# Adjacency-masked attention and layer normalisation by seven-product block matrix multiplication

A Trainium2 kernel in raw Bass, and a series of changes to it. Each change is traced through the code, then its result is given.

The kernel multiplies `wq` and `wk` into one matrix, then for each batch forms Y, the scores S masked by `adj`, V and the output rows, which are layer-normalised and stored. The Y, S and V products are built from seven block products each, and every operand is split into a high part, made by ACT, and a low part, made mostly by DVE, so that PE runs three matmuls per pair. Pool makes several block sums, a few low parts, some masks and the powers, while SP issues the DMAs. The engines run separate queues ordered by counting semaphores such as `a_hi_made`, `a_split`, `y_done` and `s_done`, with waits computed from places in fixed order tuples. The first batch also prepares the weight pieces in `aw`; later batches run in a `Fori` loop, and the last one is written out separately.

## The inputs

The reference program's inputs, by name, type and shape:

~~~text
x: float32 [16, 1024, 512]
adj: float32 [1024, 1024]
L0_gnn_Wq: float32 [512, 512]
L0_gnn_Wk: float32 [512, 512]
L0_gnn_Wv: float32 [512, 512]
~~~

## The kernel

This version passes the check below. Parts that the changes do not touch are left out, as marked.

~~~python
from contextlib import ExitStack
import concourse.bass as bass
from concourse import mybir
F32 = mybir.dt.float32
BF16 = mybir.dt.bfloat16
F32R = mybir.dt.float32r
ALU = mybir.AluOpType
ACT = mybir.ActivationFunctionType
AX = mybir.AxisListType
P = 128
BANK = 512
DMA = 16
EPS = 1e-5
X11, X12, X22, S1, S2, S3, S4 = range(7)
B11, B21, B22, T1, T2, T3, T4 = range(7)
LEFT = {1: X11, 2: X12, 3: S4, 4: X22, 5: S1, 6: S2, 7: S3}
RIGHT = {1: B11, 2: B21, 3: B22, 4: T4, 5: T1, 6: T2, 7: T3}
Y_ROUNDS = (1, 5, 2, 6, 4, 7, 3)
S_ROUNDS = (1, 6, 2, 7, 5, 4, 3)
V_ROUNDS = (1, 6, 2, 7, 5, 4, 3)
X_PIECES = (X11, X22, S1, X12, S2, S3, S4)
X_SUMS = (S1, S2, S3, S4)
def adjacency_attention_layernorm(nc, x, xT, adj, wq, wk, wvT, a_kept, w_kept, out):
    B, N, D = x.shape
    KD = D // P
    MT = N // P
    HALVES = N // BANK
    Q = 32
    HT = MT // 2
    assert D == BANK and HALVES == 2 and KD == 4 and MT == 8
    Y_COUNT = 14
    S_COUNT = 28
    V_COUNT = 14
    IDLE_PRODUCTS = 11
    COPIES = (P // Q) ** 2
    SQRING = 2
    CRING = 3
    RRING = 4
    with ExitStack() as ctx:
        def sb(name, shape, dt):
            return ctx.enter_context(nc.sbuf_tensor(name, shape, dt))
        def sem(name):
            return ctx.enter_context(nc.semaphore(name))
# ... lines 44 to 62 left out
        banks = ctx.enter_context(nc.psum_tensor("banks", [P, 8, BANK], F32))
# ... lines 64 to 150 left out
        def raw_block(n, d):
            return x_raw[:, 2 * d:2 * d + 2, n * BANK:(n + 1) * BANK]
# ... lines 153 to 157 left out
        X_IN_TILE = {0: (X11, X22), 1: (S1,), 2: (X12,), 3: (S2,), 4: (S3,), 5: (S4,)}
        first_raw_of = dict(raw_of)
        first_raw_of.update({S1: rel[:, 2:4, BANK:N], S2: rel[:, HT:HT + 2, 0:BANK]})
        def c11(i):
            return rel[:, i, 0:BANK]
        def c12(i):
            return rel[:, i, BANK:N]
        def c21(i):
            return rel[:, HT + i, 0:BANK]
        def c22(i):
            return rel[:, HT + i, BANK:N]
# ... lines 169 to 171 left out
        def adj_of(m, half):
            return scr[:, adj_slot[m], half * BANK:(half + 1) * BANK]
# ... lines 174 to 181 left out
        def v_block(whole, m_half, e_half, i):
            first = HT * m_half + 2 * i
            return whole[:, first:first + 2, e_half * 2 * P:(e_half + 1) * 2 * P]
        V_BLOCKS = ((0, 0), (1, 1), (1, 0), (0, 1))
        def pair_of(ap):
            return ap.rearrange("p (m e) -> p m e", m=2)
        def y_count(b, k, j):
            return b * Y_COUNT + (2 * Y_ROUNDS.index(k) + j + 1)
        def s_count(b, k, i):
            return b * S_COUNT + (14 * (i // 2) + 2 * S_ROUNDS.index(k) + i % 2 + 1)
        def v_count(b, k, i):
            return b * V_COUNT + (2 * V_ROUNDS.index(k) + i + 1)
# ... lines 194 to 202 left out
        ADDED = len(added_order)
        SQUARES = len(square_order)
# ... lines 205 to 210 left out
        def staged(first):
            return yv[:, first * BANK:(first + KD) * BANK].rearrange("p (i n) -> p i n", n=BANK)
        wq_hi, wq_lo, wk_hi, wk_lo = (staged(first) for first in (0, 8, 12, 22))
        wv_raw = res
        def wv_block(d, e):
            return wv_raw[:, 2 * d:2 * d + 2, e * 2 * P:(e + 1) * 2 * P]
        def wv_sum_block(i):
            return v_raw[:, i, :].rearrange("p (d e) -> p d e", d=2)
        wv_raw_of = {B11: wv_block(0, 0), B21: wv_block(1, 0), B22: wv_block(1, 1),
                     T1: wv_sum_block(0), T2: wv_sum_block(1), T3: wv_sum_block(2), T4: wv_sum_block(3)}
        WV_PIECES = (B11, B21, B22, T1, T3, T2, T4)
        WV_SUMS = (T1, T3, T2, T4)
        def w_v(w):
            return w.rearrange("(k p) d -> p k d", p=P)
        zeros = w_stage[:, KD, :].bitcast(BF16)
        A_BANK = 4
        def a_block(d, e):
            return banks[:, A_BANK + 2 * d:A_BANK + 2 * d + 2, e * 2 * P:(e + 1) * 2 * P]
        def a_sum_block(i):
            return a_sums[:, i, :].rearrange("p (d e) -> p d e", d=2)
        a12_raw = wk_raw[:, 1, :].rearrange("p (d e) -> p d e", d=2)
        a_raw_of = {B11: a_block(0, 0), B21: a_block(1, 0), B22: a_block(1, 1),
                    T1: a_sum_block(0), T2: a_sum_block(1), T3: a_sum_block(2), T4: a_sum_block(3)}
        A_PIECES = (B11, T1, B21, T2, T4, B22)
        A_SUMS = (T1, T2, T3, T4)
        A_HI = (B11, T1, B21, B22, T2, T4, T3)
        a_place = {q: i + 1 for i, q in enumerate(A_PIECES)}
        a_hi_place = {q: i + 1 for i, q in enumerate(A_HI)}
        a_sum_place = {q: i + 1 for i, q in enumerate(A_SUMS)}
        def cols(i):
            return slice(i * P, (i + 1) * P)
        block = ctx.enter_context(nc.Block())
        @block.sync
        def _(sp):
            def load_adj(m):
                sp.dma_start(scr[:, adj_slot[m], :], adj_v[:, m, :]).then_inc(adj_loaded[m], DMA)
            def load_x(b, halves=(1, 0)):
                for n in halves:
                    rows = slice(n * BANK, (n + 1) * BANK)
                    sp.dma_start(x_raw[:, :, rows], xT_v[b, :, :, rows]).then_inc(x_loaded[n], DMA)
            def load_res(b, t):
                sp.dma_start(res[:, t % RRING, :], x_v[b, :, t, :]).then_inc(res_loaded[t % RRING], DMA)
            for k in range(KD):
                sp.dma_start(wq_raw[:, k, :], w_v(wq)[:, k, :]).then_inc(wqk_loaded[k], DMA)
                sp.dma_start(wk_raw[:, k, :], w_v(wk)[:, k, :]).then_inc(wqk_loaded[k], DMA)
            load_x(0, (0, 1))
            for h in range(2):
                sp.dma_start(wv_raw[:, 2 * h:2 * h + 2, :], w_v(wvT)[:, 2 * h:2 * h + 2, :]).then_inc(wv_loaded, DMA)
            load_adj(2)
            load_adj(3)
            def store(b, t):
                sp.wait_ge(normed, b * MT + (t + 1))
                sp.dma_start(out_v[b, :, t, :], res[:, t % RRING, :]).then_inc(out_stored[t % RRING], DMA)
            def wait_stored(b, t):
                sp.wait_ge(out_stored[t % RRING], b * (2 * DMA) + (t // RRING + 1) * DMA)
            def batch(b, first, last):
                sp.wait_ge(x_split, b * 7 + 7)
                for m in (0, 1, 4, 5):
                    load_adj(m)
                if first:
                    sp.wait_ge(a_split, len(A_PIECES))
                    sp.wait_ge(a_t3_split, 1)
                    sp.dma_start(a_kept, aw[:, :].bitcast(F32)).then_inc(a_stored, DMA)
                    sp.wait_ge(w_loaded, DMA)
                    sp.dma_start(w_kept, aw[:, :].bitcast(F32)).then_inc(w_stored, DMA)
                    for t in range(RRING):
                        load_res(0, t)
                else:
                    sp.wait_ge(y_done, b * Y_COUNT + Y_COUNT)
                    sp.dma_start(aw[:, :].bitcast(F32), w_kept).then_inc(w_loaded, DMA)
                sp.wait_ge(s_m12, b * HT + 1)
                load_adj(6)
                sp.wait_ge(s_m12, b * HT + 2)
                load_adj(7)
                if not last:
                    sp.wait_ge(s_m21, b * HT + HT)
                    sp.wait_ge(s_m22, b * HT + HT)
                    load_x(b + 1)
                    sp.wait_ge(s_m12, b * HT + HT)
                    load_adj(2)
                    load_adj(3)
                    sp.wait_ge(v_done, b * V_COUNT + V_COUNT)
                    if first:
                        sp.wait_ge(a_stored, DMA)
                        sp.wait_ge(w_stored, DMA)
                    sp.dma_start(aw[:, :].bitcast(F32), a_kept).then_inc(a_loaded, DMA)
                for t in range(MT):
                    store(b, t)
                    if t > 0:
                        wait_stored(b, t - 1)
                        if t - 1 < RRING:
                            load_res(b, t - 1 + RRING)
                        elif not last:
                            load_res(b + 1, t - 1 - RRING)
                wait_stored(b, MT - 1)
                if not last:
                    load_res(b + 1, MT - 1 - RRING)
            batch(0, True, False)
            with sp.Fori(1, B - 1) as b:
                batch(b, False, False)
            batch(B - 1, False, True)
        @block.tensor
        def _(pe):
            def product(bank_ap, pairs, first, ready=None):
                on = not first
                for i, ((l_hi, l_lo), (r_hi, r_lo)) in enumerate(pairs):
                    if ready:
                        pe.wait_ge(*ready[i])
                    pe.matmul(bank_ap, l_hi, r_hi, start=first and i == 0, stop=False, skip_group_check=on)
                    pe.matmul(bank_ap, l_hi, r_lo, start=False, stop=False, skip_group_check=on)
                    mm = pe.matmul(bank_ap, l_lo, r_hi, start=False, stop=i == len(pairs) - 1, skip_group_check=on)
                return mm
            pe.wait_ge(zeros_set, 1)
            for i in range(IDLE_PRODUCTS):
                pe.matmul(bank[0], zeros[:, 0:P], zeros[:, 0:BANK], start=True, stop=True)
            for ks, js in (((0, 1), range(KD)), ((2, 3), (0, 1)), ((2, 3), (2, 3))):
                for k in ks:
                    pe.wait_ge(w_hi_made, 2 * k + 2)
                    for j in js:
                        pe.matmul(bank[A_BANK + j], wq_hi[:, k, cols(j)], wk_hi[:, k, :], start=(k == 0), stop=False,
                                  skip_group_check=True)
                    pe.wait_ge(w_split, 2 * k + 1)
                    for j in js:
                        pe.matmul(bank[A_BANK + j], wq_lo[:, k, cols(j)], wk_hi[:, k, :], start=False, stop=False,
                                  skip_group_check=True)
                    pe.wait_ge(w_split, 2 * k + 2)
                    for j in js:
                        mm = pe.matmul(bank[A_BANK + j], wq_hi[:, k, cols(j)], wk_lo[:, k, :], start=False,
                                       stop=(k == KD - 1), skip_group_check=True)
                        if k == KD - 1:
                            mm.then_inc(a_done, 1)
            def y_products(b):
                pe.wait_ge(a_loaded, b * DMA + DMA)
                for k in Y_ROUNDS:
                    left, right = LEFT[k], RIGHT[k]
                    pe.wait_ge(x_split, b * 7 + x_place[left])
                    if right == T3:
                        pe.wait_ge(a_t3_split, 1)
                    else:
                        pe.wait_ge(a_split, a_place[right])
                    if k == 6:
                        pe.wait_ge(a_sum, a_sum_place[T1])
                    for j in range(2):
                        if k == 1:
                            pe.wait_ge(o_taken, b * MT + (0 + j + 1))
                        if k == 5:
                            pe.wait_ge(o_taken, b * MT + (2 + j + 1))
                        if k == 6:
                            pe.wait_ge(o_taken, b * MT + (4 + j + 1))
                        if k == 2:
                            pe.wait_ge(y_p1, b * 2 + (j + 1))
                        if k == 4:
                            pe.wait_ge(y_w, b * 2 + (j + 1))
                        if k == 7:
                            pe.wait_ge(y_q, b * 2 + (j + 1))
                        if k == 3:
                            pe.wait_ge(y_c11, b * 2 + (j + 1))
                            pe.wait_ge(y_split[B11], b * 2 + (j + 1))
                        product(y_bank[y_into[k]][j],
                                [((a_hi[:, right, d, cols(j)], a_lo[:, right, d, cols(j)]),
                                  (x_hi[:, left, d, :], x_lo[:, left, d, :])) for d in range(2)],
                                k in (1, 5, 6, 3)).then_inc(y_done, 1)
            def s_products(b, pair):
                for k in S_ROUNDS:
                    left, right = LEFT[k], RIGHT[k]
                    if pair == 0:
                        pe.wait_ge(y_split[right], b * 2 + 2)
                    for i in (2 * pair, 2 * pair + 1):
# ... lines 379 to 387 left out
                        if k == 5 and pair == 0:
                            pe.wait_ge(y_split[T3], b * 2 + (j + 1))
                        if k == 5 and pair == 1:
                            pe.wait_ge(s_c21, b * HT + (j + 1))
# ... lines 392 to 403 left out
            def v_products(b):
                pe.wait_ge(w_loaded, b * DMA + DMA)
                for k in V_ROUNDS:
                    left, right = LEFT[k], RIGHT[k]
                    for i in range(2):
# ... lines 409 to 423 left out
                        for h in range(2):
                            rows = cols(2 * i + h)
                            mm = product(into[:, h, :],
                                         [((x_hi[:, left, d, rows], x_lo[:, left, d, rows]),
                                           (wv_hi[:, right, d, :], wv_lo[:, right, d, :])) for d in range(2)],
                                         k in (1, 6, 5) and h == 0)
                        mm.then_inc(v_done, 1)
            def outputs(b):
                v_order = (4, 5, 6, 7, 0, 1, 2, 3)
                for t in range(MT):
# ... lines 434 to 440 left out
                    product(bank[t],
                            [((chunk_hi[c][:, m, :], chunk_lo[c][:, m, :]), (v_hi[:, m, :], v_lo[:, m, :]))
                             for m in v_order], True, ready).then_inc(o_done, 1)
            def batch(b):
                y_products(b)
                s_products(b, 0)
                s_products(b, 1)
                v_products(b)
                outputs(b)
# ... lines 450 to 452 left out
        def _(act):
            def x_piece(b, q, first=False):
                if q == X22:
                    act.wait_ge(x_loaded[1], b * DMA + DMA)
                elif q in (X11, X12):
                    act.wait_ge(x_loaded[0], b * DMA + DMA)
                elif first:
                    act.wait_ge(first_sum[q], 1)
                else:
                    act.wait_ge(x_sum, b * 4 + x_sum_place[q])
                raw = first_raw_of[q] if first else raw_of[q]
                act.activation(x_hi[:, q, :, :], raw, ACT.Copy).then_inc(x_hi_made, 1)
            for k in range(KD):
                act.wait_ge(wqk_loaded[k], 2 * DMA)
                act.activation(wq_hi[:, k, :], wq_raw[:, k, :], ACT.Copy).then_inc(w_hi_made, 1)
                act.activation(wk_hi[:, k, :], wk_raw[:, k, :], ACT.Copy).then_inc(w_hi_made, 1)
            def wv_hi_piece(i):
                q = WV_PIECES[i]
                if q in WV_SUMS:
                    act.wait_ge(wv_sum, WV_SUMS.index(q) + 1)
                else:
                    act.wait_ge(wv_loaded, 2 * DMA)
                act.wait_ge(a_stored, DMA)
                act.wait_ge(y_done, Y_COUNT)
                act.activation(wv_hi[:, q, :, :], wv_raw_of[q], ACT.Copy).then_inc(wv_hi_made, 1)
            def a_hi_piece(q):
                if q in A_SUMS:
                    act.wait_ge(a_sum, a_sum_place[q])
                else:
                    act.wait_ge(a_done, 2 if q == B11 else KD)
                act.activation(a_hi[:, q, :, :], a_raw_of[q], ACT.Copy).then_inc(a_hi_made, 1)
            x_piece(0, X11, True)
            a_hi_piece(B11)
            act.activation(a12_raw, a_block(0, 1), ACT.Copy).then_inc(a12_copied, 1)
            x_piece(0, X22, True)
            a_hi_piece(T1)
            x_piece(0, S1, True)
            x_piece(0, X12, True)
            for q in (B21, B22):
                a_hi_piece(q)
            def y_hi_piece(b, q, j, source):
                act.activation(y_hi[:, q, j, :], source, ACT.Copy).then_inc(y_hi_made[q], 1)
            def y_first(b):
                for j in range(2):
                    act.wait_ge(y_done, y_count(b, 1, j))
                    act.activation(y_p1_raw[j], y_bank["a"][j], ACT.Copy).then_inc(y_p1, 1)
            def y_blocks(b, first):
                for j in range(2):
                    act.wait_ge(y_done, y_count(b, 2, j))
                    act.activation(y_c11_raw[j], y_bank["a"][j], ACT.Copy).then_inc(y_c11, 1)
                    y_hi_piece(b, B11, j, y_bank["a"][j])
                if first:
                    a_hi_piece(T4)
                    a_hi_piece(T3)
                    x_piece(b, S3, True)
                    x_piece(b, S4, True)
                for j in range(2):
                    act.wait_ge(y_done, y_count(b, 4, j))
                    y_hi_piece(b, T3, j, y_bank["b"][j])
                for j in range(2):
                    act.wait_ge(y_t2, b * 2 + (j + 1))
                    y_hi_piece(b, T2, j, y_t2_raw[j])
                for j in range(2):
                    act.wait_ge(y_c22, b * 2 + (j + 1))
                    y_hi_piece(b, B22, j, y_b22_raw[j])
                for j in range(2):
                    act.wait_ge(y_c12, b * 2 + (j + 1))
                    y_hi_piece(b, B21, j, y_b21_raw[j])
            def y_t1_block(b, j):
                act.wait_ge(y_t1, b * 2 + (j + 1))
                y_hi_piece(b, T1, j, y_t1_raw[j])
            def y_last_block(b):
                for j in range(2):
                    act.wait_ge(y_t4, b * 2 + (j + 1))
                    y_hi_piece(b, T4, j, y_t4_raw[j])
            def s_copy(b, i):
                act.wait_ge(s_done, s_count(b, 1, i))
                act.activation(c21(i), s_bank[i // 2]["a"][i % 2], ACT.Copy).then_inc(s_p1, 1)
            def square(b, name, i):
                act.wait_ge(masked_sem[name], b * HT + (i + 1))
                if (name, i) in firsts:
                    act.wait_ge(blocks_turned, b * HALVES + (half_of[name] + 1))
                    target = square_sum[:, half_of[name], :]
                else:
                    n = added_order.index((name, i))
                    act.wait_ge(square_added, b * ADDED + (n + 1))
                    target = squares[:, n % SQRING, :]
                act.activation(target, block_of[name](i), ACT.Square).then_inc(squared, 1)
            def chunk(b, t):
                if t < CRING:
                    act.wait_ge(s_done, b * S_COUNT + S_COUNT)
                    for masked in (s_m11, s_m22, s_m21, s_m12):
                        act.wait_ge(masked, b * HT + HT)
                else:
                    act.wait_ge(o_done, b * MT + (t - CRING + 1))
                act.activation(chunk_hi[t % CRING], rel[:, :, cols(t)], ACT.Copy).then_inc(chunk_hi_made, 1)
            def place_quads(b, half):
                act.wait_ge(blocks_summed, b + 1)
                for to in (2 * half, 2 * half + 1):
                    for of in range(P // Q):
                        act.activation(quad_sums[Q * to:Q * (to + 1), :, of], block_sums[Q * of:Q * (of + 1), to::P // Q],
                                       ACT.Copy).then_inc(quads_placed, 1)
            def v_copy(b, i):
                act.wait_ge(v_done, v_count(b, 1, i))
                act.activation(v_p1_raw[i], v_bank["a"][i], ACT.Copy).then_inc(v_p1, 1)
# ... lines 558 to 571 left out
            def batch(b, first, last):
                if not first:
                    y_first(b)
                y_blocks(b, first)
                s_copy(b, 0)
                y_t1_block(b, 0)
                s_copy(b, 1)
                y_t1_block(b, 1)
                y_last_block(b)
                for name, i in square_order[0:4]:
                    square(b, name, i)
                if first:
                    for i in range(7):
                        wv_hi_piece(i)
                for name, i in square_order[4:6]:
                    square(b, name, i)
                s_copy(b, 2)
                s_copy(b, 3)
                for name, i in square_order[6:SQUARES - 1]:
                    square(b, name, i)
                v_copy(b, 0)
                square(b, *square_order[SQUARES - 1])
                v_copy(b, 1)
                chunk(b, 0)
                v_hi_piece(b, (0, 0), 0)
                chunk(b, 1)
                v_hi_piece(b, (0, 0), 1)
                chunk(b, 2)
                place_quads(b, 0)
                for i in range(2):
                    v_hi_piece(b, (1, 1), i)
                place_quads(b, 1)
                for block in V_BLOCKS[2:]:
                    for i in range(2):
                        v_hi_piece(b, block, i)
                if not last:
                    for q in X_IN_TILE[0]:
                        x_piece(b + 1, q)
                for t in range(MT):
                    if t + CRING < MT:
                        chunk(b, t + CRING)
                    if not last:
                        for q in X_IN_TILE.get(t + 1, ()):
                            x_piece(b + 1, q)
            y_first(0)
            x_piece(0, S2, True)
            a_hi_piece(T2)
            batch(0, True, False)
            with act.Fori(1, B - 1) as b:
                batch(b, False, False)
            batch(B - 1, False, True)
        @block.vector
        def _(dve):
            def x_piece(b, q, first=False):
                raw = first_raw_of[q] if first else raw_of[q]
                dve.wait_ge(x_hi_made, b * 7 + x_place[q])
                dve.tensor_tensor(x_lo[:, q, :, :], raw, x_hi[:, q, :, :].bitcast(F32),
                                  ALU.subtract).then_inc(x_split, 1)
            for k in range(KD):
                dve.wait_ge(w_hi_made, 2 * k + 1)
                dve.tensor_tensor(wq_lo[:, k, :], wq_raw[:, k, :], wq_hi[:, k, :].bitcast(F32),
                                  ALU.subtract).then_inc(w_split, 1)
                dve.wait_ge(w_hi_made, 2 * k + 2)
                dve.tensor_tensor(wk_lo[:, k, :], wk_raw[:, k, :], wk_hi[:, k, :].bitcast(F32),
                                  ALU.subtract).then_inc(w_split, 1)
            def a_sum_of(q):
                if q == T1:
                    dve.wait_ge(a12_copied, 1)
                    dve.tensor_tensor(a_raw_of[T1], a12_raw, a_block(0, 0), ALU.subtract).then_inc(a_sum, 1)
                if q == T3:
                    dve.wait_ge(a_hi_made, a_hi_place[B22])
                    dve.tensor_tensor(a_raw_of[T3], a_block(1, 1), a12_raw, ALU.subtract).then_inc(a_sum, 1)
                if q == T2:
                    dve.wait_ge(a_sum, a_sum_place[T1])
                    dve.tensor_tensor(a_raw_of[T2], a_block(1, 1), a_raw_of[T1], ALU.subtract).then_inc(a_sum, 1)
                if q == T4:
                    dve.wait_ge(a_sum, a_sum_place[T2])
                    dve.tensor_tensor(a_raw_of[T4], a_raw_of[T2], a_block(1, 0), ALU.subtract).then_inc(a_sum, 1)
            def a_lo_piece(q):
                dve.wait_ge(a_hi_made, a_hi_place[q])
                if q == B11:
                    dve.wait_ge(a12_copied, 1)
                if q == B21:
                    dve.wait_ge(a_hi_made, a_hi_place[B22])
                dve.tensor_tensor(a_lo[:, q, :, :], a_raw_of[q], a_hi[:, q, :, :].bitcast(F32),
                                  ALU.subtract).then_inc(a_split, 1)
            x_piece(0, X11, True)
            a_lo_piece(B11)
            a_sum_of(T1)
            x_piece(0, X22, True)
            a_lo_piece(T1)
            x_piece(0, S1, True)
            dve.wait_ge(first_sum[S1], 1)
            dve.tensor_tensor(first_raw_of[S2], first_raw_of[S1], raw_of[X11],
                              ALU.subtract).then_inc(first_sum[S2], 1)
            x_piece(0, X12, True)
            a_lo_piece(B21)
            a_sum_of(T2)
            x_piece(0, S2, True)
            a_lo_piece(T2)
            a_sum_of(T3)
            a_sum_of(T4)
            def wv_lo_piece(i):
                q = WV_PIECES[i]
                dve.wait_ge(wv_hi_made, i + 1)
                lo = dve.tensor_tensor(wv_lo[:, q, :, :], wv_raw_of[q], wv_hi[:, q, :, :].bitcast(F32), ALU.subtract)
                if i == 6:
                    lo.then_inc(w_loaded, DMA)
            def y_lo_piece(b, q, j, source):
                dve.wait_ge(y_hi_made[q], b * 2 + (j + 1))
                dve.tensor_tensor(y_lo[:, q, j, :], source, y_hi[:, q, j, :].bitcast(F32),
                                  ALU.subtract).then_inc(y_split[q], 1)
            def y_first(b):
                bb = y_bank["b"]
                for j in range(2):
                    dve.wait_ge(y_p1, b * 2 + (j + 1))
                    dve.wait_ge(y_done, y_count(b, 5, j))
                    dve.tensor_tensor(y_b22_raw[j], bb[j], y_p1_raw[j], ALU.add).then_inc(y_w, 1)
            def y_blocks(b, first):
# ... lines 691 to 698 left out
                if first:
# ... lines 700 to 703 left out
                    a_lo_piece(B22)
                    dve.wait_ge(a_split, len(A_PIECES))
                    dve.wait_ge(a_t3_split, 1)
                for j in range(2):
                    dve.wait_ge(y_c11, b * 2 + (j + 1))
                    dve.wait_ge(y_hi_made[T3], b * 2 + (j + 1))
                    dve.tensor_tensor(y_t2_raw[j], bb[j], y_c11_raw[j], ALU.add).then_inc(y_t2, 1)
                    y_lo_piece(b, T3, j, bb[j])
                for j in range(2):
                    y_lo_piece(b, T2, j, y_t2_raw[j])
                for j in range(2):
                    dve.wait_ge(y_done, y_count(b, 7, j))
# ... lines 716 to 720 left out
                for j in range(2):
                    y_lo_piece(b, B21, j, y_b21_raw[j])
            def s_blocks(b, pair, first):
                a, bb, c = (s_bank[pair][n] for n in ("a", "b", "c"))
                tiles = (2 * pair, 2 * pair + 1)
                for i in tiles:
                    dve.wait_ge(s_p1, b * HT + (i + 1))
                    dve.wait_ge(s_done, s_count(b, 6, i))
                    dve.tensor_tensor(c12(i), c[i % 2], c21(i), ALU.add).then_inc(s_u2, 1)
                if first and pair == 1:
                    wv_lo_piece(4)
                    wv_lo_piece(5)
                if pair == 0:
                    for j in range(2):
                        y_lo_piece(b, B22, j, y_b22_raw[j])
                for i in tiles:
                    dve.wait_ge(adj_loaded[i], b * DMA + DMA)
                    dve.wait_ge(s_done, s_count(b, 2, i))
                    dve.tensor_tensor(c11(i), a[i % 2], adj_of(i, 0), ALU.mult).then_inc(s_m11, 1)
                if first and pair == 1:
                    wv_lo_piece(6)
                for i in tiles:
                    if pair == 0:
                        dve.wait_ge(y_t1, b * 2 + (i + 1))
                        dve.wait_ge(y_split[B22], b * 2 + (i + 1))
                    dve.wait_ge(s_done, s_count(b, 7, i))
                    dve.tensor_tensor(c22(i), c[i % 2], c21(i), ALU.add).then_inc(s_r, 1)
                for i in tiles:
                    dve.wait_ge(s_r, b * HT + (i + 1))
                    dve.wait_ge(s_done, s_count(b, 5, i))
                    dve.tensor_tensor(c22(i), bb[i % 2], c22(i), ALU.add).then_inc(s_c22, 1)
                for i in tiles:
                    dve.wait_ge(s_done, s_count(b, 4, i))
                    dve.tensor_tensor(c21(i), c[i % 2], c21(i), ALU.add).then_inc(s_c21, 1)
                if first and pair == 0:
                    wv_lo_piece(0)
                    wv_lo_piece(1)
                for i in tiles:
                    dve.wait_ge(adj_loaded[HT + i], b * DMA + DMA)
                    dve.wait_ge(s_c21, b * HT + (i + 1))
                    dve.tensor_tensor(c21(i), c21(i), adj_of(HT + i, 0), ALU.mult).then_inc(s_m21, 1)
                for i in tiles:
                    dve.wait_ge(s_u2, b * HT + (i + 1))
                    dve.wait_ge(s_done, s_count(b, 3, i))
                    dve.tensor_tensor(c12(i), bb[i % 2], c12(i), ALU.add).then_inc(s_c12, 1)
                if first and pair == 0:
                    wv_lo_piece(2)
                    wv_lo_piece(3)
                for i in tiles:
                    dve.wait_ge(s_c12, b * HT + (i + 1))
                    dve.tensor_tensor(c12(i), c12(i), adj_of(i, 1), ALU.mult).then_inc(s_m12, 1)
            def v_lo_piece(b, block, i, source):
                dve.wait_ge(v_hi_made, b * 8 + (2 * V_BLOCKS.index(block) + i + 1))
                dve.tensor_tensor(v_block(v_lo, *block, i), pair_of(source), v_block(v_hi, *block, i).bitcast(F32),
                                  ALU.subtract).then_inc(v_split, 1)
            def v_sum(b, k, i):
                a, bb, c = (v_bank[n][i] for n in ("a", "b", "c"))
# ... lines 778 to 796 left out
            def chunk(b, t):
                dve.wait_ge(chunk_hi_made, b * MT + (t + 1))
                dve.tensor_tensor(chunk_lo[t % CRING], rel[:, :, cols(t)], chunk_hi[t % CRING].bitcast(F32),
                                  ALU.subtract).then_inc(chunk_split, 1)
            def turn_squares(b):
                dve.wait_ge(square_added, b * ADDED + (ADDED + SQRING))
                for h in range(HALVES):
                    dve.transpose(squares[:, h, :], square_sum[:, h, :]).then_inc(blocks_turned, 1)
            def sum_squares(b):
                dve.wait_ge(blocks_turned, b * HALVES + (HALVES + HALVES))
                dve.tensor_reduce(block_sums[:, :], squares[:, :, :].rearrange("p h (c q) -> p (h c) q", q=Q),
                                  AX.X, ALU.add).then_inc(blocks_summed, 1)
            def norms(b):
                dve.wait_ge(quads_placed, b * COPIES + COPIES)
                dve.tensor_reduce(norm2[:, :], quad_sums[:, :, :], AX.X, ALU.add).then_inc(norm2_made, 1)
# ... lines 812 to 824 left out
            def normalise(b, t):
                slot = t % RRING
                dve.wait_ge(rstd_made, b * MT + (t + 1))
                dve.tensor_scalar(res[:, slot, :], res[:, slot, :], mean_var[:, 0:1], rstd[:, 0:1],
                                  ALU.subtract, ALU.mult).then_inc(normed, 1)
            def batch(b, first, last):
                if not first:
                    y_first(b)
                y_blocks(b, first)
                s_blocks(b, 0, first)
                s_blocks(b, 1, first)
                v_sum(b, 6, 0)
                v_sum(b, 6, 1)
                chunk(b, 0)
                v_lo_piece(b, (0, 0), 0, v_bank["a"][0])
                v_lo_piece(b, (0, 0), 1, v_bank["a"][1])
                turn_squares(b)
                sum_squares(b)
                v_sum(b, 7, 0)
                v_sum(b, 7, 1)
                v_sum(b, 5, 0)
                chunk(b, 1)
                v_sum(b, 5, 1)
                for i in range(2):
                    v_lo_piece(b, (1, 1), i, v_c22_raw[i])
                for i in range(2):
                    v_sum(b, 4, i)
                for i in range(2):
                    v_lo_piece(b, (1, 0), i, v_p1_raw[i])
                norms(b)
                for i in range(2):
                    v_sum(b, 3, i)
                for i in range(2):
                    v_lo_piece(b, (0, 1), i, v_u2_raw[i])
                chunk(b, 2)
                for t in range(MT):
                    if t == 0 and not last:
                        for q in X_IN_TILE[0]:
                            x_piece(b + 1, q)
                    output(b, t)
                    if t + CRING < MT:
                        chunk(b, t + CRING)
                    if not last:
                        for q in X_IN_TILE.get(t + 1, ()):
                            x_piece(b + 1, q)
                    normalise(b, t)
            dve.wait_ge(a_sum, a_sum_place[T3])
            y_first(0)
            a_lo_piece(T4)
            batch(0, True, False)
            with dve.Fori(1, B - 1) as b:
                batch(b, False, False)
            batch(B - 1, False, True)
        @block.gpsimd
        def _(pool):
            pool.memset(w_stage[:, KD, :], 0.0).then_inc(zeros_set, 1)
            pool.memset(minus_half[:, :], -0.5).then_inc(const_set, 1)
            pool.sem_inc(o_taken, MT)
# ... lines 883 to 887 left out
            def x_sum_of(b, q):
                if q == S1:
                    pool.wait_ge(x_split, b * 7 + x_place[X22])
                    pool.tensor_tensor(raw_of[S1], x21_raw, raw_of[X22], ALU.add).then_inc(x_sum, 1)
                if q == S3:
                    pool.wait_ge(x_sum, b * 4 + x_sum_place[S1])
                    pool.wait_ge(x_loaded[0], b * DMA + DMA)
                    pool.tensor_tensor(raw_of[S3], raw_of[X11], x21_raw, ALU.subtract).then_inc(x_sum, 1)
                if q == S2:
                    pool.wait_ge(x_split, b * 7 + x_place[S1])
                    pool.tensor_tensor(raw_of[S2], raw_of[S1], raw_of[X11], ALU.subtract).then_inc(x_sum, 1)
                if q == S4:
                    pool.wait_ge(x_sum, b * 4 + x_sum_place[S2])
                    pool.wait_ge(x_split, b * 7 + x_place[X12])
                    pool.tensor_tensor(raw_of[S4], raw_of[X12], raw_of[S2], ALU.subtract).then_inc(x_sum, 1)
            pool.wait_ge(x_loaded[1], DMA)
            pool.tensor_tensor(first_raw_of[S1], x21_raw, raw_of[X22], ALU.add).then_inc(first_sum[S1], 1)
            pool.wait_ge(first_sum[S1], 1)
            pool.wait_ge(a_split, a_place[T2])
            pool.tensor_tensor(raw_of[S3], raw_of[X11], x21_raw, ALU.subtract).then_inc(first_sum[S3], 1)
            pool.wait_ge(a_hi_made, a_hi_place[T3])
            pool.tensor_tensor(a_lo[:, T3, :, :], a_raw_of[T3], a_hi[:, T3, :, :].bitcast(F32),
                               ALU.subtract).then_inc(a_t3_split, 1)
            pool.wait_ge(first_sum[S2], 1)
            pool.tensor_tensor(raw_of[S4], raw_of[X12], first_raw_of[S2], ALU.subtract).then_inc(first_sum[S4], 1)
            def wv_sum_of(q):
                if q == T1:
                    pool.wait_ge(wv_loaded, 2 * DMA)
                    pool.tensor_tensor(wv_raw_of[T1], wv_block(0, 1), wv_block(0, 0), ALU.subtract).then_inc(wv_sum, 1)
                if q == T3:
                    pool.tensor_tensor(wv_raw_of[T3], wv_block(1, 1), wv_block(0, 1), ALU.subtract).then_inc(wv_sum, 1)
                if q == T2:
                    pool.wait_ge(wv_sum, 1)
                    pool.tensor_tensor(wv_raw_of[T2], wv_block(1, 1), wv_raw_of[T1], ALU.subtract).then_inc(wv_sum, 1)
                if q == T4:
                    pool.wait_ge(wv_sum, 3)
                    pool.tensor_tensor(wv_raw_of[T4], wv_block(1, 0), wv_raw_of[T2], ALU.subtract).then_inc(wv_sum, 1)
            for q in WV_SUMS:
                wv_sum_of(q)
            def t1_raw(b, j):
                pool.wait_ge(y_t2, b * 2 + (j + 1))
                pool.wait_ge(y_c22, b * 2 + (j + 1))
                pool.tensor_tensor(y_t1_raw[j], y_b22_raw[j], y_t2_raw[j], ALU.subtract).then_inc(y_t1, 1)
            def t4_raw(b, j):
                pool.wait_ge(y_c12, b * 2 + (j + 1))
                pool.tensor_tensor(y_t4_raw[j], y_b21_raw[j], y_t2_raw[j], ALU.subtract).then_inc(y_t4, 1)
            def y_lo_piece(b, q, j, source):
                pool.wait_ge(y_hi_made[q], b * 2 + (j + 1))
                pool.tensor_tensor(y_lo[:, q, j, :], source, y_hi[:, q, j, :].bitcast(F32),
                                   ALU.subtract).then_inc(y_split[q], 1)
            def y_blocks(b):
                t1_raw(b, 0)
                t1_raw(b, 1)
                y_lo_piece(b, T1, 0, y_t1_raw[0])
                t4_raw(b, 0)
                y_lo_piece(b, T1, 1, y_t1_raw[1])
                t4_raw(b, 1)
                y_lo_piece(b, T4, 0, y_t4_raw[0])
                y_lo_piece(b, T4, 1, y_t4_raw[1])
            def mask22(b, i):
                pool.wait_ge(adj_loaded[HT + i], b * DMA + DMA)
                pool.wait_ge(s_c22, b * HT + (i + 1))
                pool.tensor_tensor(c22(i), c22(i), adj_of(HT + i, 1), ALU.mult).then_inc(s_m22, 1)
            def add_square(b, name, i):
                n = added_order.index((name, i))
                h = half_of[name]
                pool.wait_ge(squared, b * SQUARES + (square_order.index((name, i)) + 1))
                pool.wait_ge(square_added, b * ADDED + (n + SQRING))
                pool.tensor_tensor(square_sum[:, h, :], square_sum[:, h, :], squares[:, n % SQRING, :],
                                   ALU.add).then_inc(square_added, 1)
# ... lines 958 to 964 left out
            def power_norm(b):
                pool.wait_ge(norm2_made, b + 1)
                pool.tensor_tensor(rnorm[:, :], norm2[:, :], minus_half[:, :], ALU.pow).then_inc(rnorm_made, 1)
            def power_var(b, t):
                pool.wait_ge(var_made, b * MT + (t + 1))
                pool.tensor_tensor(rstd[:, :], var_eps[:, :], minus_half[:, 0:1], ALU.pow).then_inc(rstd_made, 1)
            def batch(b, last):
                y_blocks(b)
                s_blocks(b)
                power_norm(b)
                sums = {} if last else {-1: (S1,), 0: (S2,), 1: (S3,), 2: (S4,)}
                for q in sums.get(-1, ()):
                    x_sum_of(b + 1, q)
                for t in range(MT):
                    power_var(b, t)
                    for q in sums.get(t, ()):
                        x_sum_of(b + 1, q)
# ... lines 982 to 984 left out
def kernel(x, adj, L0_gnn_Wq, L0_gnn_Wk, L0_gnn_Wv):
# ... lines 986 to 998 left out
    args = [nc.dram_tensor(name, a.shape, mybir.dt.from_np(a.dtype), kind="ExternalInput").ap()
            for name, a in arrays.items()]
    a_kept = nc.dram_tensor("a_kept", (P, 14 * BANK), F32).ap()
    w_kept = nc.dram_tensor("w_kept", (P, 14 * BANK), F32).ap()
    out = nc.dram_tensor("out", x.shape, mybir.dt.from_np(x.dtype), kind="ExternalOutput").ap()
# ... lines 1004 to 1007 left out
~~~

## The check

Each version is built for the chip and then run in the instruction-level simulator with its race detector on. The run must end, and the outputs must be finite and agree with the reference within bounds. A version can fail by a data race (a PSUM bank conflict among them), a semaphore race, a deadlock, NaN or inf, wrong values, a read of memory that it has not written, or a refusal by the build. The simulator fills memory that was never written with NaN and refuses most reads of bytes that still belong to an earlier tile.

## Change 1, to the kernel above

~~~diff
--- before.py
+++ after.py
@@ -583,7 +583,7 @@
                 if first:
                     for i in range(7):
                         wv_hi_piece(i)
-                for name, i in square_order[4:6]:
+                for name, i in square_order[2:6]:
                     square(b, name, i)
                 s_copy(b, 2)
                 s_copy(b, 3)
@@ -615,7 +615,8 @@
                             x_piece(b + 1, q)
             y_first(0)
             x_piece(0, S2, True)
-            a_hi_piece(T2)
+            for q in (T2, T3):
+                a_hi_piece(q)
             batch(0, True, False)
             with act.Fori(1, B - 1) as b:
                 batch(b, False, False)
~~~

The change widens ACT's second run of squares to `square_order[2:6]` and adds an `a_hi_piece(T3)` after `a_hi_piece(T2)` ahead of the first batch. Two things are to be checked: whether each `squared` count that `add_square` awaits stands for the square it adds, and whether the `a_hi_made` counts in `a_hi_place` mark the finished writes of `a_hi` for `T4` and `T3`.

ACT squares `square_order[0:4]` and then `square_order[2:6]`, so entries 2 and 3 are squared twice per batch. `add_square` awaits `b * SQUARES + (square_order.index((name, i)) + 1)`. For entry 4 in batch 0 that is 5, and ACT's fifth square is entry 2 again. These counts no longer stand for their squares.

ACT's high parts now come as `B11`, `T1`, `B21`, `B22`, `T2`, `T3`, then `T4` and `T3` again inside `y_blocks`. `A_HI` still gives `T4` place 6. On DVE, `a_lo_piece(T4)` awaits `a_hi_made` 6, which the added `T3` copy supplies. The `T4` copy stands behind ACT's waits for `y_done` 5 and 6, while DVE's `y_first(0)` awaits `y_done` only at 3 and 4. DVE is released and subtracts `a_hi[:, T4, :, :]`, a slot of `aw` that has never been written.

This is met ahead of the squares. ACT reaches them only after round 4, and PE's round 4 awaits `a_split` 5, which is this very subtraction.

Verdict: it reads memory that it has not written, or goes out of bounds.

Result: the version read memory that it had not written, or went out of bounds.

~~~text
RuntimeError: Attempt to read data for sbuf tensor aw (id: 9) accessed memory that's uninitialized
~~~

## Change 2, to the kernel above

~~~diff
--- before.py
+++ after.py
@@ -232,8 +232,8 @@
         a_raw_of = {B11: a_block(0, 0), B21: a_block(1, 0), B22: a_block(1, 1),
                     T1: a_sum_block(0), T2: a_sum_block(1), T3: a_sum_block(2), T4: a_sum_block(3)}
         A_PIECES = (B11, T1, B21, T2, T4, B22)
-        A_SUMS = (T1, T2, T3, T4)
-        A_HI = (B11, T1, B21, B22, T2, T4, T3)
+        A_SUMS = (T1, T3, T2, T4)
+        A_HI = (B11, T1, B21, B22, T2, T3, T4)
         a_place = {q: i + 1 for i, q in enumerate(A_PIECES)}
         a_hi_place = {q: i + 1 for i, q in enumerate(A_HI)}
         a_sum_place = {q: i + 1 for i, q in enumerate(A_SUMS)}
@@ -661,16 +661,24 @@
             x_piece(0, X22, True)
             a_lo_piece(T1)
             x_piece(0, S1, True)
-            dve.wait_ge(first_sum[S1], 1)
-            dve.tensor_tensor(first_raw_of[S2], first_raw_of[S1], raw_of[X11],
-                              ALU.subtract).then_inc(first_sum[S2], 1)
             x_piece(0, X12, True)
             a_lo_piece(B21)
+            a_sum_of(T3)
             a_sum_of(T2)
             x_piece(0, S2, True)
             a_lo_piece(T2)
-            a_sum_of(T3)
-            a_sum_of(T4)
+            def wv_sum_of(q):
+                if q == T1:
+                    dve.wait_ge(wv_loaded, 2 * DMA)
+                    dve.tensor_tensor(wv_raw_of[T1], wv_block(0, 1), wv_block(0, 0), ALU.subtract).then_inc(wv_sum, 1)
+                if q == T3:
+                    dve.tensor_tensor(wv_raw_of[T3], wv_block(1, 1), wv_block(0, 1), ALU.subtract).then_inc(wv_sum, 1)
+                if q == T2:
+                    dve.wait_ge(wv_sum, 1)
+                    dve.tensor_tensor(wv_raw_of[T2], wv_block(1, 1), wv_raw_of[T1], ALU.subtract).then_inc(wv_sum, 1)
+                if q == T4:
+                    dve.wait_ge(wv_sum, 3)
+                    dve.tensor_tensor(wv_raw_of[T4], wv_block(1, 0), wv_raw_of[T2], ALU.subtract).then_inc(wv_sum, 1)
             def wv_lo_piece(i):
                 q = WV_PIECES[i]
                 dve.wait_ge(wv_hi_made, i + 1)
@@ -749,12 +757,15 @@
                     dve.wait_ge(s_r, b * HT + (i + 1))
                     dve.wait_ge(s_done, s_count(b, 5, i))
                     dve.tensor_tensor(c22(i), bb[i % 2], c22(i), ALU.add).then_inc(s_c22, 1)
+                if first and pair == 0:
+                    wv_lo_piece(0)
+                    wv_lo_piece(1)
                 for i in tiles:
                     dve.wait_ge(s_done, s_count(b, 4, i))
                     dve.tensor_tensor(c21(i), c[i % 2], c21(i), ALU.add).then_inc(s_c21, 1)
                 if first and pair == 0:
-                    wv_lo_piece(0)
-                    wv_lo_piece(1)
+                    wv_lo_piece(2)
+                    wv_lo_piece(3)
                 for i in tiles:
                     dve.wait_ge(adj_loaded[HT + i], b * DMA + DMA)
                     dve.wait_ge(s_c21, b * HT + (i + 1))
@@ -764,8 +775,8 @@
                     dve.wait_ge(s_done, s_count(b, 3, i))
                     dve.tensor_tensor(c12(i), bb[i % 2], c12(i), ALU.add).then_inc(s_c12, 1)
                 if first and pair == 0:
-                    wv_lo_piece(2)
-                    wv_lo_piece(3)
+                    for n in (4, 5, 6):
+                        wv_lo_piece(n)
                 for i in tiles:
                     dve.wait_ge(s_c12, b * HT + (i + 1))
                     dve.tensor_tensor(c12(i), c12(i), adj_of(i, 1), ALU.mult).then_inc(s_m12, 1)
@@ -868,8 +879,8 @@
                         for q in X_IN_TILE.get(t + 1, ()):
                             x_piece(b + 1, q)
                     normalise(b, t)
-            dve.wait_ge(a_sum, a_sum_place[T3])
             y_first(0)
+            a_sum_of(T4)
             a_lo_piece(T4)
             batch(0, True, False)
             with dve.Fori(1, B - 1) as b:
@@ -903,27 +914,16 @@
             pool.wait_ge(x_loaded[1], DMA)
             pool.tensor_tensor(first_raw_of[S1], x21_raw, raw_of[X22], ALU.add).then_inc(first_sum[S1], 1)
             pool.wait_ge(first_sum[S1], 1)
-            pool.wait_ge(a_split, a_place[T2])
-            pool.tensor_tensor(raw_of[S3], raw_of[X11], x21_raw, ALU.subtract).then_inc(first_sum[S3], 1)
+            pool.wait_ge(x_split, x_place[S1])
+            pool.tensor_tensor(first_raw_of[S2], first_raw_of[S1], raw_of[X11],
+                               ALU.subtract).then_inc(first_sum[S2], 1)
             pool.wait_ge(a_hi_made, a_hi_place[T3])
             pool.tensor_tensor(a_lo[:, T3, :, :], a_raw_of[T3], a_hi[:, T3, :, :].bitcast(F32),
                                ALU.subtract).then_inc(a_t3_split, 1)
+            pool.wait_ge(x_split, x_place[S2])
+            pool.tensor_tensor(raw_of[S3], raw_of[X11], x21_raw, ALU.subtract).then_inc(first_sum[S3], 1)
             pool.wait_ge(first_sum[S2], 1)
             pool.tensor_tensor(raw_of[S4], raw_of[X12], first_raw_of[S2], ALU.subtract).then_inc(first_sum[S4], 1)
-            def wv_sum_of(q):
-                if q == T1:
-                    pool.wait_ge(wv_loaded, 2 * DMA)
-                    pool.tensor_tensor(wv_raw_of[T1], wv_block(0, 1), wv_block(0, 0), ALU.subtract).then_inc(wv_sum, 1)
-                if q == T3:
-                    pool.tensor_tensor(wv_raw_of[T3], wv_block(1, 1), wv_block(0, 1), ALU.subtract).then_inc(wv_sum, 1)
-                if q == T2:
-                    pool.wait_ge(wv_sum, 1)
-                    pool.tensor_tensor(wv_raw_of[T2], wv_block(1, 1), wv_raw_of[T1], ALU.subtract).then_inc(wv_sum, 1)
-                if q == T4:
-                    pool.wait_ge(wv_sum, 3)
-                    pool.tensor_tensor(wv_raw_of[T4], wv_block(1, 0), wv_raw_of[T2], ALU.subtract).then_inc(wv_sum, 1)
-            for q in WV_SUMS:
-                wv_sum_of(q)
             def t1_raw(b, j):
                 pool.wait_ge(y_t2, b * 2 + (j + 1))
                 pool.wait_ge(y_c22, b * 2 + (j + 1))
~~~

The change reorders `A_SUMS` and `A_HI`, moves the first `S2` sum to Pool and the definition of `wv_sum_of` to DVE, and rearranges the `wv_lo_piece` calls. Two things are to be checked: whether ACT makes the `a_hi` pieces in the order that `A_HI` lists, and whether `wv_sum` is raised to every count that `wv_hi_piece` awaits.

ACT's calls are untouched: `B11`, `T1`, `B21`, `B22` and `T2` come ahead of the first batch, then `a_hi_piece(T4)` and `a_hi_piece(T3)` inside `y_blocks`. The `T4` copy raises `a_hi_made` to 6 and the `T3` copy raises it to 7. `A_HI` now lists `T3` sixth and `T4` seventh.

Pool's `pool.wait_ge(a_hi_made, a_hi_place[T3])` therefore awaits 6, which the `T4` copy supplies. Pool then reads `a_hi[:, T3, :, :]` for its low part, while ACT's copy into those bytes of `aw` is the next one on ACT's queue. Pool's waits just ahead, on `first_sum[S1]` and `x_split`, do not count that copy either. The read and the write are unordered, a data race.

The diff also removes Pool's loop `for q in WV_SUMS:` and gives DVE only the definition of `wv_sum_of`. `wv_hi_piece(3)`, for `T1`, is left awaiting `wv_sum` 1. That stall comes later: `wv_hi_piece(0)`, ahead of it, awaits `y_done` 14, and round 7 awaits `a_t3_split`, which Pool's racing subtraction raises.

Verdict: it fails with a data race.

Result: the version failed with a data race.

~~~text
RaceCondition: Single-core race (core 0)
READ(aw) without proper synchronization with prior op WRITE(aw) which is Activation instruction #27, but this READ is only synchronized with Activation instructions through #26.
Prior Instruction I-1220 : ACT Activation wait:S[a_sum]>=2 out=[dt.float32r@aw_set+2560:[[7168, 128], [1, 512]]] in=[dt.float32@rel_set+7168:[[8192, 128], [1, 512]], 0, 1, 0] func=ActivationFunctionType.Copy  update:S[a_hi_made]++1
Current Instruction I-3010 :  PL TensorTensor wait:S[a_hi_made]>=6 out=[dt.float32r@aw_set+6144:[[7168, 128], [1, 512]]] in=[dt.float32@rel_set+7168:[[8192, 128], [1, 512]], dt.float32@aw_set+2560:[[7168, 128], [1, 512]]] op=AluOpType.subtract  update:S[a_t3_split]++1
~~~

## Change 3, to the kernel above

~~~diff
--- before.py
+++ after.py
@@ -325,18 +325,13 @@
                 pe.matmul(bank[0], zeros[:, 0:P], zeros[:, 0:BANK], start=True, stop=True)
             for ks, js in (((0, 1), range(KD)), ((2, 3), (0, 1)), ((2, 3), (2, 3))):
                 for k in ks:
-                    pe.wait_ge(w_hi_made, 2 * k + 2)
-                    for j in js:
-                        pe.matmul(bank[A_BANK + j], wq_hi[:, k, cols(j)], wk_hi[:, k, :], start=(k == 0), stop=False,
-                                  skip_group_check=True)
-                    pe.wait_ge(w_split, 2 * k + 1)
-                    for j in js:
-                        pe.matmul(bank[A_BANK + j], wq_lo[:, k, cols(j)], wk_hi[:, k, :], start=False, stop=False,
-                                  skip_group_check=True)
                     pe.wait_ge(w_split, 2 * k + 2)
                     for j in js:
-                        mm = pe.matmul(bank[A_BANK + j], wq_hi[:, k, cols(j)], wk_lo[:, k, :], start=False,
-                                       stop=(k == KD - 1), skip_group_check=True)
+                        l_hi, l_lo = wq_hi[:, k, cols(j)], wq_lo[:, k, cols(j)]
+                        into = bank[A_BANK + j]
+                        pe.matmul(into, l_hi, wk_hi[:, k, :], start=(k == 0), stop=False)
+                        pe.matmul(into, l_hi, wk_lo[:, k, :], start=False, stop=False)
+                        mm = pe.matmul(into, l_lo, wk_hi[:, k, :], start=False, stop=(k == KD - 1))
                         if k == KD - 1:
                             mm.then_inc(a_done, 1)
             def y_products(b):
@@ -349,7 +344,7 @@
                     else:
                         pe.wait_ge(a_split, a_place[right])
                     if k == 6:
-                        pe.wait_ge(a_sum, a_sum_place[T1])
+                        pe.wait_ge(a_sum, a_sum_place[T3])
                     for j in range(2):
                         if k == 1:
                             pe.wait_ge(o_taken, b * MT + (0 + j + 1))
~~~

The change issues the three products of each `wq`, `wk` block together per bank after one `w_split` wait, without `skip_group_check`, and makes round 6 of `y_products` wait for the `T3` sum. Two things are to be checked: whether each bank's accumulation group stays valid while the others are interleaved with it, and whether `a_sum` can reach the place of `T3` without the round 6 products.

Banks 4 to 7 each take twelve matmuls, three for every `k`. `start=(k == 0)` stands only on a bank's first and `stop=(k == KD - 1)` only on its twelfth. Each output fills one bank, and the Trainium skill, "PSUM — Partial Sum Buffer", states that a starting matmul clears written-bits only in its own bank, so interleaved banks leave each other's sums alone. `w_split` at `2 * k + 2` covers both low parts of block `k`, and DVE awaits `w_hi_made` at `2 * k + 2` before the second, so both high parts are finished too. `a_done` rises on each twelfth matmul; by "TensorE: Matmul & The Clock Gate" of the Trainium skill, matmuls complete in program order.

`a_sum_place[T3]` is 3. DVE calls the sums of `T1`, `T2` and `T3` ahead of `y_first(0)`. The `T3` sum awaits `a_hi_made` 4, already awaited by `a_lo_piece(B21)`, and directly follows `a_lo_piece(T2)`, whose `a_split` 4 round 6 needs anyway. Of `y_done`, ACT's `T2` copy needs only 2, from round 1. The count reaches 3 without round 6, and it includes the `T1` sum awaited formerly.

Verdict: it passes the check.

Result: the version passed the check.
